# Direct placement of the last two groups' masked keys by Pool, ACT and DVE, and an earlier slot for the last output projection

A Trainium2 kernel in raw Bass, reviewed for correctness before it was run.

## The reference

~~~python
import numpy as np
import jax
import jax.numpy as jnp
def _softmax(x, axis=-1):
    return jax.nn.softmax(x, axis=axis)
def _gelu(x):
    return jax.nn.gelu(x, approximate=True)
def _silu(x):
    return jax.nn.silu(x)
def _sigmoid(x):
    return jax.nn.sigmoid(x)
def _layernorm(x, axis=-1, eps=1e-05):
    m = jnp.mean(x, axis=axis, keepdims=True)
    v = jnp.var(x, axis=axis, keepdims=True)
    return (x - m) / jnp.sqrt(v + eps)
def _scatter_add(tgt, idx, src, axis=0):
    return tgt.at[idx].add(src)
def _segment_sum(src, seg, n):
    return jax.ops.segment_sum(src, seg, n)
kernel_name = 'mk_cond_resid_d2_seqx_r8_08b205'
def setup_inputs(seed: int=0):
    np.random.seed(seed)
    _w = jnp.asarray
    def _rec_inputs():
        import jax
        import jax.numpy as jnp
        _rk = jax.random.key(seed)
        x = -0.0003929 + 0.9999 * jax.random.normal(jax.random.fold_in(_rk, 1), (128, 32, 256), jnp.float32)
        _lenS = 32 - jax.random.randint(jax.random.fold_in(_rk, 7), (128,), 0, max(1, 32 // 4) + 1, jnp.int32)
        _lenS2 = 32 - jax.random.randint(jax.random.fold_in(_rk, 8), (128,), 0, max(1, 32 // 4) + 1, jnp.int32)
        cond_2048 = 0.00782532 + 1.00527 * jax.random.normal(jax.random.fold_in(_rk, 11), (128, 256), jnp.float32)
        return (x, cond_2048)
    x, cond_2048 = _rec_inputs()
    def _L0_cond_setup():
        import jax, jax.numpy as jnp
        import numpy as np
        HEADS = 16
        EPS = 1e-06
        def _rms_norm(x, g):
            xf = x.astype(jnp.float32)
            y = xf * jax.lax.rsqrt(jnp.mean(xf * xf, axis=-1, keepdims=True) + EPS)
            return y.astype(x.dtype) * g
        key = jax.random.key(seed)
        ks = jax.random.split(key, 6)
        b, n, dim, emb_dim = (4, 256, 256, 256)
        d_head = dim // HEADS
        return {'x': jax.random.normal(ks[0], (b, n, dim), jnp.float32), 'emb': jax.random.normal(ks[1], (b, 1, emb_dim), jnp.float32), 'W_emb': jax.random.normal(ks[2], (emb_dim, 2 * dim), jnp.float32) * emb_dim ** (-0.5), 'b_emb': jnp.zeros((2 * dim,), jnp.float32), 'g_norm': jnp.ones((dim,), jnp.float32), 'W_qkv': jax.random.normal(ks[3], (dim, 3 * dim), jnp.float32) * dim ** (-0.5), 'g_q': jnp.ones((d_head,), jnp.float32), 'g_k': jnp.ones((d_head,), jnp.float32), 'W_out': jax.random.normal(ks[4], (dim, dim), jnp.float32) * dim ** (-0.5)}
    _L0_cond_all = _L0_cond_setup()
    _L0_cond_in = {k: v for k, v in _L0_cond_all.items() if k in ('W_emb', 'b_emb', 'g_norm', 'W_qkv', 'g_q', 'g_k', 'W_out')}
    del _L0_cond_all
    def _L1_cond_setup():
        import jax, jax.numpy as jnp
        import numpy as np
        B, T, D = (16, 128, 256)
        key = jax.random.key(seed)
        k0, k1, k2, k3 = jax.random.split(key, 4)
        scale = 1.0 / np.sqrt(D)
        return {'initial_state': jax.random.normal(k0, (B, D), jnp.float32), 'inputs': jax.random.normal(k1, (B, T, D), jnp.float32), 'W_ih': jax.random.normal(k2, (D, 3 * D), jnp.float32) * scale, 'W_hh': jax.random.normal(k3, (D, 3 * D), jnp.float32) * scale, 'b_ih': jnp.zeros((3 * D,), jnp.float32), 'b_hh': jnp.zeros((3 * D,), jnp.float32)}
    _L1_cond_all = _L1_cond_setup()
    _L1_cond_in = {k: v for k, v in _L1_cond_all.items() if k in ('W_ih', 'W_hh', 'b_ih', 'b_hh')}
    del _L1_cond_all
    return {'x': x, 'cond_2048': cond_2048, 'L0_cond_W_emb': _L0_cond_in['W_emb'], 'L0_cond_b_emb': _L0_cond_in['b_emb'], 'L0_cond_g_norm': _L0_cond_in['g_norm'], 'L0_cond_W_qkv': _L0_cond_in['W_qkv'], 'L0_cond_g_q': _L0_cond_in['g_q'], 'L0_cond_g_k': _L0_cond_in['g_k'], 'L0_cond_W_out': _L0_cond_in['W_out'], 'L1_cond_W_ih': _L1_cond_in['W_ih'], 'L1_cond_W_hh': _L1_cond_in['W_hh'], 'L1_cond_b_ih': _L1_cond_in['b_ih'], 'L1_cond_b_hh': _L1_cond_in['b_hh']}
def reference(x, cond_2048, L0_cond_W_emb, L0_cond_b_emb, L0_cond_g_norm, L0_cond_W_qkv, L0_cond_g_q, L0_cond_g_k, L0_cond_W_out, L1_cond_W_ih, L1_cond_W_hh, L1_cond_b_ih, L1_cond_b_hh):
    import jax
    import jax.numpy as jnp
    def _L0_cond_ref(x, emb, W_emb, b_emb, g_norm, W_qkv, g_q, g_k, W_out):
        import jax, jax.numpy as jnp
        import numpy as np
        HEADS = 16
        EPS = 1e-06
        def _rms_norm(x, g):
            xf = x.astype(jnp.float32)
            y = xf * jax.lax.rsqrt(jnp.mean(xf * xf, axis=-1, keepdims=True) + EPS)
            return y.astype(x.dtype) * g
        b, n, dim = x.shape
        h = HEADS
        d = dim // h
        scale_shift = emb @ W_emb + b_emb
        scale, shift = jnp.split(scale_shift, 2, axis=-1)
        xn = _rms_norm(x, g_norm) * (1.0 + scale) + shift
        qkv = xn @ W_qkv
        qkv = qkv.reshape(b, n, 3, h, d)
        q, k, v = jnp.moveaxis(qkv, 2, 0)
        q = jnp.swapaxes(q, 1, 2)
        k = jnp.swapaxes(k, 1, 2)
        v = jnp.swapaxes(v, 1, 2)
        q = _rms_norm(q, g_q)
        k = _rms_norm(k, g_k)
        logits = jnp.einsum('bhqd,bhkd->bhqk', q, k) * d ** (-0.5)
        attn = jax.nn.softmax(logits, axis=-1)
        o = jnp.einsum('bhqk,bhkd->bhqd', attn, v)
        o = jnp.swapaxes(o, 1, 2).reshape(b, n, dim)
        return o + o @ W_out
    def _L1_cond_ref(initial_state, inputs, W_ih, W_hh, b_ih, b_hh):
        import jax, jax.numpy as jnp
        import numpy as np
        B, T, D = (16, 128, 256)
        def cell(h, x):
            gi = x @ W_ih + b_ih
            gh = h @ W_hh + b_hh
            i_r, i_z, i_n = jnp.split(gi, 3, axis=-1)
            h_r, h_z, h_n = jnp.split(gh, 3, axis=-1)
            r = jax.nn.sigmoid(i_r + h_r)
            z = jax.nn.sigmoid(i_z + h_z)
            n = jnp.tanh(i_n + r * h_n)
            h_new = (1.0 - z) * n + z * h
            return (h_new, h_new)
        xs = jnp.swapaxes(inputs, 0, 1)
        _, hs = jax.lax.scan(cell, initial_state, xs)
        return jnp.swapaxes(hs, 0, 1)
    x = x + _L0_cond_ref(x, cond_2048[:, None, :], L0_cond_W_emb, L0_cond_b_emb, L0_cond_g_norm, L0_cond_W_qkv, L0_cond_g_q, L0_cond_g_k, L0_cond_W_out)
    x = x + _L1_cond_ref(cond_2048, x, L1_cond_W_ih, L1_cond_W_hh, L1_cond_b_ih, L1_cond_b_hh)
    return x
_drawn_inputs = setup_inputs
def setup_inputs(seed=0):
    import zlib
    import numpy as np
    out = dict(_drawn_inputs(seed))
    spreads = {'L0_cond_b_emb': (0.0, 0.1),
     'L0_cond_g_norm': (1.0, 0.2),
     'L0_cond_g_q': (1.0, 0.2),
     'L0_cond_g_k': (1.0, 0.2),
     'L1_cond_b_ih': (0.0, 0.318),
     'L1_cond_b_hh': (0.0, 0.46)}
    factors = {}
    for name, (base, spread) in spreads.items():
        noise = np.random.default_rng([zlib.crc32(name.encode()), seed]).standard_normal(out[name].shape)
        drawn = base * np.exp(spread * noise) if base else spread * noise
        out[name] = jnp.asarray(drawn.astype(out[name].dtype))
    for name, factor in factors.items():
        out[name] = (out[name] * factor).astype(out[name].dtype)
    return out
~~~

## The kernel before

This version passed the check below.

Parts that the change does not touch are left out, as marked.

~~~python
from contextlib import ExitStack
import concourse.bass as bass
from concourse import mybir
F32 = mybir.dt.float32
F32R = mybir.dt.float32r
ALU = mybir.AluOpType
ACT = mybir.ActivationFunctionType
AX_X = mybir.AxisListType.X
P = 128
B, T, D = 128, 32, 256
HEADS, DH = 16, 16
KC = D // P
GB = P // T
NG = B // GB
HC = HEADS // KC
PB = 32
NB = P // PB
KEY_STRIPS = ((0, 1), (1, 2), (3, 1))
BANK = 512
VW = DH + 1
RMS_EPS = 1e-6
SUM_SCALE_X = (4.0 / D) ** 0.5
SUM_SCALE_QK = (4.0 / DH) ** 0.5
LAG_QK = 3
PE_X2T, PE_V, PE_S, PE_PV, PE_QKT, PE_OUT, PE_XT, PE_QK = 11, 4, 7, 8, 5, 10, 2, 3
ACT_LN, ACT_V, ACT_X2T, ACT_QKT, ACT_EXP, ACT_SQX, ACT_SQK, ACT_OT, ACT_XN, ACT_XHAT = 1, 4, 11, 5, 7, 0, 3, 9, 2, 1
DVE_QKN, DVE_SS, DVE_OT, DVE_MAX, DVE_RCP, DVE_XMOD, DVE_RES, DVE_O, DVE_PT = 4, 3, 8, 6, 7, 1, 9, 7, 6
POOL_XN, POOL_KEYS, POOL_OT, POOL_XLO, POOL_NEWTON = 3, 6, 10, 3, 1
SP_V, SP_KEYS = 5, 6
UNROLL = 4
FIRST_NORMED = 4
FIRST_PAIR = 2
FIRST_LOOPED = 12
FIRST_SPREAD = 7
def adaptive_attention_gru(
    nc: bass.Bass, x, cond, w_emb, b_emb, g_norm, w_qkv, g_q, g_k, w_out, w_ih, w_hh, b_ih, b_hh, out,
):
    ctx = ExitStack()
    with ctx:
        def sb(name, shape, dt=F32):
            return ctx.enter_context(nc.sbuf_tensor(name, shape, dt))
        def bank(name):
            return ctx.enter_context(nc.psum_tensor(name, [P, BANK], F32))
        def sem(name):
            return ctx.enter_context(nc.semaphore(name))
        ident = sb("ident", [P, P])
        stage_w = sb("stage_w", [P, KC, 3 * D])
# ... lines 48 to 80 left out
        NS = 2 * HEADS + 1
# ... lines 82 to 92 left out
        KD, KM = 2 * 2 * 2 * D, 2 * 2 * D
# ... lines 94 to 124 left out
        p_s = ctx.enter_context(nc.psum_tensor("bank3", [P, 2 * BANK], F32))
# ... lines 126 to 178 left out
        xn_hi_ready = sem("xn_hi_ready")
        xn_lo_ready = sem("xn_lo_ready")
        qk_ps = sem("qk_ps")
        v_ps = sem("v_ps")
        sq_ready = sem("sq_ready")
        qkn_ready = sem("qkn_ready")
        v_ready = sem("v_ready")
        v_diag_ready = [sem("v_diag_ready0"), sem("v_diag_ready1")]
        qkT_ps = sem("qkT_ps")
        qkT_ready = sem("qkT_ready")
        k_masked_ready = sem("k_masked_ready")
        k_diag_ready = [sem("k_diag_ready0"), sem("k_diag_ready1")]
        scores_clear = sem("scores_clear")
        square_x_free = sem("square_x_free")
        xhat_free = sem("xhat_free")
        s_ps = sem("s_ps")
        max_ready = sem("max_ready")
        logits_ready = sem("logits_ready")
        probs_ready = sem("probs_ready")
        probsT_ready = sem("probsT_ready")
        o_ps = sem("o_ps")
        inv_ready = sem("inv_ready")
        o_ready = sem("o_ready")
        oT_ready = sem("oT_ready")
        oT_hi_ready = sem("oT_hi_ready")
# ... lines 204 to 218 left out
        pair_hi_ready = sem("pair_hi_ready")
        pair_lo_ready = sem("pair_lo_ready")
        yT_ready = sem("yT_ready")
        y_ready = sem("y_ready")
        last_sum = [sem(f"last_sum{c}") for c in range(KC)]
        last_y_ready = [sem(f"last_y_ready{c}") for c in range(KC)]
        out_done = [sem(f"out_done{s}") for s in range(4)]
        def group(base, u, lag, count=NG):
            g = base + (u - lag)
            if isinstance(g, int) and not 0 <= g < count:
                return None
            return g
        def later(g, n):
            return not isinstance(g, int) or g >= n
        def spread(g, slot, parts):
            return (g - slot) * (8 * parts) + 16 * parts
        def pipeline(eng, body, last):
            for i in range(FIRST_LOOPED):
                body(i - i % UNROLL, i % UNROLL)
            with eng.Fori(FIRST_LOOPED // UNROLL, NG // UNROLL) as q:
                for u in range(UNROLL):
                    body(q * UNROLL, u)
            for i in range(NG, last + 1):
                body(i - i % UNROLL, i % UNROLL)
        def turn_is(base, u, number):
            return isinstance(base, int) and base + u == number
        def capped(g, n):
            return min(g + n, NG) if isinstance(g, int) else g + n
        def norm_item(base, u, lag):
            n = group(base, u, lag, NG + LAG_QK)
            return None if isinstance(n, int) and n < LAG_QK else n
        def norm_columns(n):
            return 0, (NS - 1 if isinstance(n, int) and not FIRST_NORMED <= n < NG else NS)
        gru_banks = ((p_qkT, p_qk[0], p_qk[1], p_s[:, 0:BANK]), (p_vx2, p_s[:, BANK:2 * BANK], p_o, p_xTw))
        def gru_bank(pair_slot, chunk, part):
            return gru_banks[pair_slot][2 * chunk + part]
        def pair_index(base, n):
            return (base // 4) * 2 + n if isinstance(base, int) else turn[0] * 2 + n
        def has_pair(base, n):
            return not isinstance(base, int) or base // 2 + n < T // 2
# ... lines 259 to 270 left out
        R_COL, Z_COL, IN_COL, HN_COL = 0, 2 * B, 0, 2 * B
        block = ctx.enter_context(nc.Block())
        @block.sync
        def _(sp):
# ... lines 275 to 287 left out
            for row, gain in ((18, g_q), (19, g_k)):
                sp.dma_start(vec_rows[row:row + 1, :].rearrange("o (h d) -> o h d", d=DH),
                             gain.unsqueeze(0).unsqueeze(0).broadcast_to([1, HC, DH])).then_inc(vec_loaded, 16)
            load_x(FIRST_PAIR, 4, x_loaded[0])
            sp.wait_ge(qk_loaded[0], 16)
# ... lines 293 to 299 left out
            sp.wait_ge(ones_ready, 2)
            def place_values(v, slot, place):
                sp.wait_ge(v_ready, v + 1)
                for b in range(GB):
                    rows = slice(T * b, T * b + T)
                    sp.dma_start(v_diag[rows, place, b, :, :].rearrange("p h f -> p (h f)"),
                                 v_rows[rows, slot, :, :].rearrange("p h f -> p (h f)"))\
                      .then_inc(v_diag_ready[slot], 16)
            def place_keys(g, slot):
                sp.wait_ge(k_masked_ready, g + 1)
                for i, (first, count) in enumerate(KEY_STRIPS):
                    rows = slice(PB * first, PB * (first + count))
                    sp.dma_start(k_diag[rows, slot, i % 2, :, :, :].rearrange("p r j k -> p (r j k)"),
                                 k_masked[rows, slot, :, :].rearrange("p r f -> p (r f)"))\
                      .then_inc(k_diag_ready[slot], 16)
            def body(base, u):
                v = group(base, u, SP_V)
                if v is not None:
                    place_values(v, (u - SP_V) % 2, (u - SP_V) % 4)
                g = group(base, u, SP_KEYS)
                if g is not None:
                    place_keys(g, (u - SP_KEYS) % 2)
                if turn_is(base, u, SP_V):
                    load_x(4 * FIRST_SPREAD, NG, x_loaded[FIRST_SPREAD])
            pipeline(sp, body, NG - 1 + max(SP_V, SP_KEYS))
            out_blocks = out.rearrange("(j q) t (c i a) -> i q c j t a", q=PB, c=KC, a=PB)
            sp.wait_ge(x2T_ready, NG)
            def store(t, s, c):
                for i in range(NB):
                    sp.dma_start(out_blocks[i, :, c, :, t, :],
                                 y_out[PB * i:PB * i + PB, s, c, :].rearrange("p (j a) -> p j a", a=PB))\
                      .then_inc(out_done[s], 16)
            with sp.Fori(0, T // 4 - 1) as q:
# ... lines 333 to 343 left out
            for i in range(NB // 2):
                sp.dma_start(out_blocks[i, :, 1, :, T - 1, :],
                             y_out[PB * i:PB * i + PB, 3, 1, :].rearrange("p (j a) -> p j a", a=PB))\
                  .then_inc(out_done[3], 16)
            for done in out_done:
                sp.wait_ge(done, 16 * KC * NB * (T // 4))
        @block.gpsimd
        def _(pool):
# ... lines 352 to 354 left out
                               pattern=[[-1, P]], channel_multiplier=1).then_inc(ident_ready, 1)
            pool.memset(x_in[:, :, D:D + 1], (4.0 * RMS_EPS) ** 0.5 / SUM_SCALE_X).then_inc(eps_ready, 1)
            def mask_keys(k, slot):
                pool.wait_ge(qkT_ready, k + 1)
                if later(k, 2):
                    pool.wait_ge(k_diag_ready[slot], spread(k - 2, slot, len(KEY_STRIPS)))
                if isinstance(k, int) and k == 0:
                    pool.wait_ge(vec_ready, 3)
                pool.tensor_tensor(k_masked[:, slot, :, :],
                                   qkT[:, slot, D:2 * D].unsqueeze(1).broadcast_to([P, 2, D]),
                                   gqk_parity[:, :].unsqueeze(2).broadcast_to([P, 2, D]),
                                   ALU.mult).then_inc(k_masked_ready, 1)
            def shift(g, slot):
                pool.wait_ge(xmod_ready, g + 1)
                if isinstance(g, int) and g == 0:
                    pool.wait_ge(mod_ready, 1)
                if later(g, 2):
                    pool.wait_ge(xn_lo_ready, g - 1)
                pool.tensor_tensor(xn[:, slot, :].rearrange("p (c b t) -> p c b t", c=KC, b=GB),
                                   xmod[:, slot, :].rearrange("p (c b t) -> p c b t", c=KC, b=GB),
                                   mod_shift[:, :, g, :].unsqueeze(3).broadcast_to([P, KC, GB, T]),
                                   ALU.add).then_inc(xn_ready, 1)
            def attention_low_part(o, slot):
                pool.wait_ge(oT_hi_ready, o + 1)
                if later(o, 2):
# ... lines 380 to 390 left out
            def newton(n, nslot):
                lo, hi = norm_columns(n)
                y0, a, b = rs0[:, nslot, lo:hi], newton_a[:, nslot, lo:hi], newton_b[:, nslot, lo:hi]
                pool.wait_ge(rs0_ready, n + 1)
                pool.tensor_tensor(a, y0, y0, ALU.mult).then_inc(newton_step, 1)
                pool.wait_ge(newton_step, 3 * n + 1)
                pool.tensor_tensor(b, a, ss[:, nslot, lo:hi], ALU.mult).then_inc(newton_step, 1)
                pool.wait_ge(newton_step, 3 * n + 2)
                pool.tensor_tensor(a, threes[:, lo:hi], b, ALU.subtract).then_inc(newton_step, 1)
                pool.wait_ge(newton_step, 3 * n + 3)
                pool.tensor_tensor(rs[:, nslot, lo:hi], a, y0, ALU.mult).then_inc(rs_ready, 1)
            def body(base, u):
                g = group(base, u, POOL_XN)
                if g is not None:
                    shift(g, (u - POOL_XN) % 2)
                k = group(base, u, POOL_KEYS)
                if k is not None:
                    mask_keys(k, (u - POOL_KEYS) % 2)
                o = group(base, u, POOL_OT)
                if o is not None:
                    attention_low_part(o, (u - POOL_OT) % 2)
                g = group(base, u, POOL_XLO)
                if g is not None:
                    input_low_part(g, (u - POOL_XLO) % 2)
                if turn_is(base, u, POOL_XLO):
                    second_norms()
                n = norm_item(base, u, POOL_NEWTON)
                if n is not None:
                    newton(n, (u - POOL_NEWTON) % 2)
            pool.memset(threes[:, :], 3.0).then_inc(threes_ready, 1)
# ... lines 421 to 425 left out
            def second_norms():
                second = [norm_first[:, i, FIRST_PAIR:FIRST_NORMED] for i in range(7)]
                pool.wait_ge(rs0_ready, LAG_QK)
                pool.tensor_tensor(second[4], second[3], second[3], ALU.mult).then_inc(newton_step, LAG_QK)
                pool.wait_ge(newton_step, LAG_QK)
                pool.tensor_tensor(second[5], second[4], second[0], ALU.mult).then_inc(newton_step, LAG_QK)
                pool.wait_ge(newton_step, 2 * LAG_QK)
                pool.tensor_tensor(second[4], threes[:, 0:FIRST_PAIR], second[5], ALU.subtract)\
                    .then_inc(newton_step, LAG_QK)
                pool.wait_ge(newton_step, 3 * LAG_QK)
                pool.tensor_tensor(second[6], second[4], second[3], ALU.mult).then_inc(rs_ready, LAG_QK)
            pipeline(pool, body, NG - 1 + POOL_OT)
            pool.wait_ge(x2T_ready, NG)
            def split_pair(u, slot):
                pool.wait_ge(pair_hi_ready, u + 1)
# ... lines 441 to 444 left out
            def step(base, s):
                t = base + s
                for c in range(KC):
                    pool.wait_ge(z_ready[c], t + 1)
                    pool.tensor_tensor(zh[:, c, :], z_g[:, c, :], h[:, (s + 1) % 2, c, :],
                                       ALU.mult).then_inc(zh_ready[c], 1)
                if isinstance(t, int) and t == T - 1:
                    return
# ... lines 453 to 463 left out
        def _(act):
# ... lines 465 to 512 left out
            def roots(n, nslot):
# ... lines 514 to 519 left out
                act.activation(rs0[:, nslot, lo:hi], ln_ms[:, nslot, lo:hi], ACT.Exp,
                               scale=-0.5).then_inc(rs0_ready, 1)
            def values(v, slot):
                act.wait_ge(v_ps, v + 1)
                if later(v, 4):
                    act.wait_ge(o_ps, v - 3)
                if later(v, 2):
                    act.wait_ge(v_diag_ready[slot], spread(v - 2, slot, GB))
                act.copy(v_rows[:, slot, :, 0:DH], p_v.rearrange("p (h d) -> p h d", h=HEADS)).then_inc(v_ready, 1)
            def result(d):
                act.wait_ge(x2T_ps, d + 1)
                act.copy(x2T[:, :].rearrange("p (c t g b) -> p c t g b", c=KC, t=T, b=GB)[:, :, :, d, :],
                         p_x2T.rearrange("p (c b t) -> p c t b", c=KC, b=GB)).then_inc(x2T_ready, 1)
            def queries_keys(g, slot):
                act.wait_ge(qkT_ps, g + 1)
                if later(g, 2):
                    act.wait_ge(k_masked_ready, g - 1)
                    act.wait_ge(s_ps, g - 1)
                act.copy(qkT[:, slot, :], p_qkT[:, :]).then_inc(qkT_ready, 1)
            def exponentials(g, slot):
                act.wait_ge(logits_ready, g + 1)
                act.activation(logits[:, slot, :], logits[:, slot, :], ACT.Exp).then_inc(probs_ready, 1)
            def input_squares(n, nslot):
                if isinstance(n, int):
                    if n % 4 == 0:
                        act.wait_ge(x_loaded[n // 4], 16)
                    if n == FIRST_LOOPED - 1:
                        for loaded in x_loaded[FIRST_LOOPED // 4:]:
                            act.wait_ge(loaded, 16)
                act.wait_ge(ssx_ready, n)
                act.wait_ge(rs_ready, n - 1)
                act.sem_inc(square_x_free, 1)
                act.activation(square_x[:, :], x_in[:, n, :], ACT.Square, scale=SUM_SCALE_X,
                               accum_out=ss[:, nslot, NS - 1:NS]).then_inc(ssx_ready, 1)
            def query_key_squares(g, slot):
                act.wait_ge(qk_ps, g + 1)
                if isinstance(g, int) and g == 0:
                    act.wait_ge(eps_ready, 2)
                act.activation(square_qk[:, :, 0:DH], p_qk[slot][:, :].rearrange("p (h d) -> p h d", d=DH), ACT.Square,
                               scale=SUM_SCALE_QK).then_inc(sq_ready, 1)
            def attention_high_part(g, slot):
                act.wait_ge(oT_ready, g + 1)
# ... lines 562 to 570 left out
            def scaled_input(n, slot):
                first = isinstance(n, int) and n < FIRST_NORMED
                if first and n < FIRST_PAIR:
                    act.wait_ge(first_norm, 6)
                else:
                    act.wait_ge(rs_ready, LAG_QK if first else n + 1)
                if later(n, 2):
                    act.wait_ge(xT_ps, n - 1)
                act.sem_inc(xhat_free, 1)
                act.activation(xhat[:, slot, :], x_in[:, n, 0:D], ACT.Copy,
                               scale=norm_first[:, 6, n:n + 1] if first else rs[:, slot, NS - 1:NS])\
                   .then_inc(xhat_ready, 1)
            def body(base, u):
                n = norm_item(base, u, ACT_LN)
                if n is not None:
                    roots(n, (u - ACT_LN) % 2)
                v = group(base, u, ACT_V)
                if v is not None:
                    values(v, (u - ACT_V) % 2)
                d = group(base, u, ACT_X2T)
                if d is not None:
                    result(d)
                if turn_is(base, u, NG + ACT_QKT):
                    gate_weights()
                g = group(base, u, ACT_QKT)
                if g is not None:
                    queries_keys(g, (u - ACT_QKT) % 2)
                g = group(base, u, ACT_EXP)
                if g is not None:
                    exponentials(g, (u - ACT_EXP) % 2)
                n = group(base, u, ACT_SQX)
                if n is not None and later(n, FIRST_NORMED):
                    input_squares(n, (u - ACT_SQX) % 2)
                g = group(base, u, ACT_SQK)
                if g is not None:
                    query_key_squares(g, (u - ACT_SQK) % 2)
                g = group(base, u, ACT_OT)
                if g is not None:
                    attention_high_part(g, (u - ACT_OT) % 2)
                m = group(base, u, ACT_XN)
                if m is not None:
                    input_high_part(m, (u - ACT_XN) % 2)
                n = group(base, u, ACT_XHAT)
                if n is not None and not turn_is(base, u, ACT_XHAT + 1):
                    scaled_input(n, (u - ACT_XHAT) % 2)
                if turn_is(base, u, ACT_XHAT):
                    scaled_input(1, 1)
                    projection_weights(1)
                    second_norms()
                for i in range(2 * KC):
                    if turn_is(base, u, FIRST_LOOPED - 2 * KC + i):
                        load_gate_weights(i)
                if turn_is(base, u, ACT_XN):
                    value_weights()
            pipeline(act, body, NG - 1 + ACT_X2T)
            act.wait_ge(x2T_ready, NG)
            def split_pair(u, slot):
                act.copy(pair_hi[:, slot, :, :], x2T_pair(u)).then_inc(pair_hi_ready, 1)
# ... lines 629 to 632 left out
            def step(base, s):
                t = base + s
                pair_slot, e = s // 2, s % 2
                for c in range(KC):
# ... lines 637 to 643 left out
                    act.activation(omz[:, c, :], z_in, ACT.Sigmoid, bias=bneg[:, KC + c:KC + c + 1],
                                   scale=-1.0).then_inc(omz_ready[c], 1)
                    act.wait_ge(npre_ready[c], t + 1)
                    act.activation(n_g[:, c, :], npre[:, c, :], ACT.Tanh,
# ... lines 648 to 658 left out
        def _(dve):
# ... lines 660 to 668 left out
            dve.wait_ge(first_norm, 2)
            dve.tensor_tensor(first[4], first[3], first[3], ALU.mult).then_inc(first_norm, 1)
            dve.wait_ge(first_norm, 3)
            dve.tensor_tensor(first[5], first[4], first[0], ALU.mult).then_inc(first_norm, 1)
            dve.wait_ge(first_norm, 4)
            dve.tensor_tensor(first[4], threes[:, 0:FIRST_PAIR], first[5], ALU.subtract).then_inc(first_norm, 1)
            dve.wait_ge(first_norm, 5)
            dve.tensor_tensor(first[6], first[4], first[3], ALU.mult).then_inc(first_norm, 1)
            def modulation():
                dve.wait_ge(vec_cols_ready, 1)
# ... lines 679 to 686 left out
            def shifts_and_gains():
# ... lines 688 to 694 left out
                dve.scalar_tensor_tensor(out=gqk[:, :], in0=gq_col, scalar=DH ** -0.5, in1=gk_col,
                                         op0=ALU.mult, op1=ALU.mult).then_inc(vec_ready, 1)
                dve.wait_ge(parity_step, 2)
                dve.wait_ge(vec_ready, 2)
                dve.tensor_scalar(gqk_parity[:, :], parity[:, :], gqk[:, 0:1], None, ALU.mult).then_inc(vec_ready, 1)
            def projection_weights(c):
                dve.wait_ge(wqk_hi_ready, c + 1)
# ... lines 702 to 719 left out
            def gru_biases():
                dve.tensor_tensor(bsum[:, :], bih[:, 0:2 * KC], bhh[:, 0:2 * KC], ALU.add).then_inc(gru_bias, 1)
                dve.wait_ge(gru_bias, 1)
                dve.tensor_scalar(bneg[:, :], bsum[:, :], -1.0, None, ALU.mult).then_inc(gru_bias_ready, 1)
            def gate_weights(c):
                dve.wait_ge(wih_hi_ready, 1)
                dve.tensor_tensor(wih_lo[:, c, :], stage_w[:, c, :], wih_hi[:, c, :].bitcast(F32),
                                  ALU.subtract).then_inc(wih_ready, 1)
            def normalized(g, slot, nslot):
# ... lines 729 to 731 left out
                dve.tensor_tensor(qkn[:, slot, :].rearrange("p (h d) -> p h d", d=DH),
                                  p_qk[slot][:, :].rearrange("p (h d) -> p h d", d=DH),
                                  rs[:, nslot, 0:2 * HEADS].unsqueeze(2).broadcast_to([P, 2 * HEADS, DH]),
                                  ALU.mult).then_inc(qkn_ready, 1)
            def sums_of_squares(g, nslot):
                dve.wait_ge(sq_ready, g + 1)
                dve.tensor_reduce(ss[:, nslot, 0:2 * HEADS], square_qk[:, :, :],
                                  AX_X, ALU.add).then_inc(ssqk_ready, 1)
            def attention_transposed(o, slot):
                dve.wait_ge(o_ready, o + 1)
                if later(o, 2):
                    dve.wait_ge(oT_lo_ready, o - 1)
                dve.transpose(oT[:, slot, :], o_sb[:, slot, :]).then_inc(oT_ready, 1)
            def maxima(g, slot):
                dve.wait_ge(s_ps, g + 1)
                dve.tensor_reduce(row_max[:, slot, :].rearrange("p (i h) -> p i h", i=2), s_heads, AX_X,
                                  ALU.max).then_inc(max_ready, 1)
            def shifted_scores(g, slot):
                dve.wait_ge(max_ready, g + 1)
                if later(g, 2):
                    dve.wait_ge(probsT_ready, g - 1)
                dve.tensor_tensor(logits[:, slot, :].rearrange("p (i h k) -> p i h k", i=2, k=T), s_heads,
                                  row_max[:, slot, :].rearrange("p (i h) -> p i h", i=2).unsqueeze(3)
                                  .broadcast_to([P, 2, HEADS // 2, T]),
                                  ALU.subtract).then_inc(logits_ready, 1)
            o_heads = p_o[:, 0:GB * HEADS // 4 * VW].rearrange("p (n f) -> p n f", f=VW)
# ... lines 758 to 760 left out
            def attention_output(o, slot):
                dve.wait_ge(inv_ready, o + 1)
                dve.tensor_tensor(o_sb[:, slot, :].rearrange("p (n d) -> p n d", d=DH), o_heads[:, :, 0:DH],
                                  inv_sum[:, slot, :].unsqueeze(2).broadcast_to([P, HEADS, DH]),
                                  ALU.mult).then_inc(o_ready, 1)
            def modulated(g, slot):
                dve.wait_ge(xT_ps, g + 1)
                if isinstance(g, int) and g == 0:
                    dve.wait_ge(scale_ready, 1)
                if later(g, 2):
                    dve.wait_ge(xn_ready, g - 1)
                dve.tensor_tensor(xmod[:, slot, :].rearrange("p (c b t) -> p c b t", c=KC, b=GB),
                                  p_xT.rearrange("p (c b t) -> p c b t", c=KC, b=GB),
                                  mod_scale[:, :, g, :].unsqueeze(3).broadcast_to([P, KC, GB, T]),
                                  ALU.mult).then_inc(xmod_ready, 1)
            def residual(o, slot):
                dve.wait_ge(w_ps, o + 1)
# ... lines 778 to 781 left out
                dve.wait_ge(probs_ready, g + 1)
                if later(g, 2):
                    dve.wait_ge(o_ps, g - 1)
                dve.transpose(probsT[:, slot, :, :].rearrange("p h q -> p (h q)"), logits[:, slot, :])\
                   .then_inc(probsT_ready, 1)
            def body(base, u):
                g = group(base, u, DVE_QKN)
                if g is not None:
                    normalized(g, (u - DVE_QKN) % 2, (u - DVE_QKN + LAG_QK) % 2)
                g = group(base, u, DVE_SS)
                if g is not None:
                    sums_of_squares(g, u % 2)
                o = group(base, u, DVE_OT)
                if o is not None:
                    attention_transposed(o, (u - DVE_OT) % 2)
                g = group(base, u, DVE_MAX)
                if g is not None:
                    maxima(g, (u - DVE_MAX) % 2)
                    shifted_scores(g, (u - DVE_MAX) % 2)
                o = group(base, u, DVE_RCP)
                if o is not None:
                    reciprocals(o, (u - DVE_RCP) % 2)
                g = group(base, u, DVE_XMOD)
                if g is not None:
                    modulated(g, (u - DVE_XMOD) % 2)
                o = group(base, u, DVE_RES)
                if o is not None:
                    residual(o, (u - DVE_RES) % 2)
                if turn_is(base, u, NG - 2 + DVE_RES):
                    gate_weights(0)
                if turn_is(base, u, NG - 1 + DVE_RES):
                    gate_weights(1)
                o = group(base, u, DVE_O)
# ... lines 815 to 817 left out
                if g is not None:
                    probs_transposed(g, (u - DVE_PT) % 2)
                if turn_is(base, u, 0):
                    modulation()
                if turn_is(base, u, DVE_XMOD):
# ... lines 823 to 847 left out
            def step(base, s):
                t = base + s
                pair_slot, e = s // 2, s % 2
                for c in range(KC):
                    xnh = gru_bank(pair_slot, c, 1)
                    dve.wait_ge(r_ready[c], t + 1)
                    dve.scalar_tensor_tensor(out=rh[:, c, :], in0=xnh[:, HN_COL:HN_COL + B],
                                             scalar=bhh[:, 2 * KC + c:2 * KC + c + 1], in1=r_g[:, c, :],
                                             op0=ALU.add, op1=ALU.mult).then_inc(rh_ready[c], 1)
                    dve.wait_ge(rh_ready[c], t + 1)
                    dve.tensor_tensor(npre[:, c, :], xnh[:, IN_COL + e * B:IN_COL + e * B + B], rh[:, c, :],
# ... lines 859 to 861 left out
                    dve.wait_ge(n_ready[c], t + 1)
                    dve.tensor_tensor(zn[:, c, :], omz[:, c, :], n_g[:, c, :], ALU.mult).then_inc(zn_ready[c], 1)
                    dve.wait_ge(zn_ready[c], t + 1)
                    dve.wait_ge(zh_ready[c], t + 1)
# ... lines 866 to 872 left out
        def _(pe):
            def products(dst, hi, lo, whi, wlo, start=True):
# ... lines 875 to 878 left out
                return last
            def keep_busy(tile, count):
                for _ in range(count):
                    pe.transpose(tile[:, 0:P], ident[:, :], ident[:, :])
# ... lines 883 to 937 left out
            def first_query_key_products():
                terms = [(xn_hi, wqkv_hi), (xn_hi, wqkv_lo), (xn_lo, wqkv_hi)]
                ready = [((xn_hi_ready, 1), (wqk_hi_ready, KC)), ((wqk_ready, KC),), ((xn_lo_ready, 1),)]
                for i, (x_part, w_part) in enumerate(terms):
                    for signal, count in ready[i]:
                        pe.wait_ge(signal, count)
                    for c in range(KC):
                        last = pe.matmul(p_qk[0][:, :], x_part[:, 0, c * P:c * P + P], w_part[:, c, 0:2 * D],
# ... lines 946 to 976 left out
                    pe.wait_ge(x2T_ready, d)
                for c in range(KC):
                    last = pe.transpose(p_x2T[:, c * P:c * P + P], x2[:, slot, c * P:c * P + P], ident[:, :])
                last.then_inc(x2T_ps, 1)
            def query_key_transposes(g, slot):
                pe.wait_ge(qkn_ready, g + 1)
                if later(g, 1):
                    pe.wait_ge(qkT_ready, g)
                for m in range(2 * KC):
                    last = pe.transpose(p_qkT[:, m * P:m * P + P], qkn[:, slot, m * P:m * P + P], ident[:, :])
                last.then_inc(qkT_ps, 1)
            def scores(g, slot):
                pe.wait_ge(k_diag_ready[slot], spread(g, slot, len(KEY_STRIPS)))
                if later(g, 1):
                    pe.wait_ge(logits_ready, g)
                pe.sem_inc(scores_clear, 1)
                for c in range(KC):
                    for b in range(GB):
                        for i in range(2):
                            rows = slice(2 * PB * i, 2 * PB * i + 2 * PB)
                            last = pe.matmul(s_tiles[i][T * b:T * b + T, c * P:c * P + P]
                                             .rearrange("p (r n k) -> p n r k", r=2, k=T),
                                             qkT[rows, slot, c * P + T * b:c * P + T * b + T],
                                             k_diag[rows, slot, :, :, GB * c + b, :], start=True, stop=True)
                last.then_inc(s_ps, 1)
            def attention_products(g, slot, place):
                pe.wait_ge(probsT_ready, g + 1)
                pe.wait_ge(v_diag_ready[slot], spread(g, slot, GB))
                if later(g, 1):
                    pe.wait_ge(o_ready, g)
                for hq in range(HEADS // 4):
                    for j in range(4):
# ... lines 1009 to 1011 left out
                        dst = p_o[32 * j:32 * j + 32, 0:GB * HEADS // 4 * VW]\
                            .rearrange("p (b n f) -> p b n f", b=GB, f=VW)[:, :, hq, :]
                        last = pe.matmul(dst, probsT[:, slot, column, :], v_diag[:, place, :, head, :],
                                         start=True, stop=True)
                last.then_inc(o_ps, 1)
            def output_projection(g, slot):
                pe.wait_ge(oT_lo_ready, g + 1)
                pe.wait_ge(xmod_ready, capped(g, PE_OUT - PE_XT))
                if isinstance(g, int) and g == 0:
                    pe.wait_ge(wo_ready, 1)
                if later(g, 1):
# ... lines 1023 to 1025 left out
                         [wo_hi[:, c, :] for c in range(KC)], [wo_lo[:, c, :] for c in range(KC)])\
                    .then_inc(w_ps, 1)
            def first_state_gates(c, k):
                pe.wait_ge(hh_loaded, 16 * KC)
                pe.wait_ge(qkT_ready, NG)
                pe.wait_ge(qkn_ready, NG)
                if c == 1:
                    pe.wait_ge(logits_ready, NG)
                state_gates(0, c, k, opens=True)
            def body(base, u):
                if turn_is(base, u, PE_QK):
                    keep_busy(p_qk[1], 5)
                d = group(base, u, PE_X2T)
                if d is not None:
                    result_transposes(d, (u - PE_X2T) % 2)
                g = group(base, u, PE_V)
                if g is not None:
                    value_projection(g, (u - PE_V) % 2)
                g = group(base, u, PE_S)
                if g is not None:
                    scores(g, (u - PE_S) % 2)
                g = group(base, u, PE_PV)
                if g is not None:
                    attention_products(g, (u - PE_PV) % 2, (u - PE_PV) % 4)
                g = group(base, u, PE_QKT)
                if g is not None:
                    query_key_transposes(g, (u - PE_QKT) % 2)
                g = group(base, u, PE_OUT)
                if g is not None:
                    output_projection(g, (u - PE_OUT) % 2)
                g = group(base, u, PE_XT)
                if g is not None:
                    input_transposes(g, (u - PE_XT) % 2)
                if turn_is(base, u, PE_QK):
                    keep_busy(p_qk[1], 9)
                g = group(base, u, PE_QK)
                if g is not None:
                    query_key_products(g, (u - PE_QK) % 2)
                for i, (c, k) in enumerate(((0, 0), (0, 1), (1, 0), (1, 1))):
                    if turn_is(base, u, NG - 1 + PE_QKT + i):
                        first_state_gates(c, k)
                if turn_is(base, u, NG - 1 + PE_OUT):
                    unread_products(1, 6)
            def unread_products(slot, count):
                for i in range(count):
                    pe.matmul(p_o[:, 0:P], oT_hi[:, slot, (i % KC) * P:(i % KC) * P + P], wo_hi[:, i % KC, 0:P],
                              start=True, stop=True)
            pipeline(pe, body, NG - 1 + PE_X2T)
            unread_products(1, 6)
            keep_busy(p_o, 7)
            pe.wait_ge(x2T_ready, NG)
            pe.wait_ge(wih_ready, KC)
            for c in range(KC):
# ... lines 1079 to 1098 left out
_INS = ['x', 'cond_2048', 'L0_cond_W_emb', 'L0_cond_b_emb', 'L0_cond_g_norm', 'L0_cond_W_qkv', 'L0_cond_g_q',
        'L0_cond_g_k', 'L0_cond_W_out', 'L1_cond_W_ih', 'L1_cond_W_hh', 'L1_cond_b_ih', 'L1_cond_b_hh']
_OUTS = [((B, T, D), 'float32')]
def kernel(**inputs):
# ... lines 1103 to 1108 left out
    for name in _INS:
        a = _np.ascontiguousarray(inputs[name])
        arrays[f"in_{name}_dram"] = a
        args.append(nc.dram_tensor(f"in_{name}_dram", a.shape, _mybir.dt.from_np(a.dtype), kind="ExternalInput").ap())
    for i, (shape, dtype) in enumerate(_OUTS):
        dt = _mybir.dt.from_np(_np.dtype(dtype))
        args.append(nc.dram_tensor(f"out_{i}_dram", shape, dt, kind="ExternalOutput").ap())
# ... lines 1116 to 1119 left out
~~~

## The change

For the last two batch groups, the masked keys no longer go through `k_masked` and three SP DMAs. Pool, ACT and DVE each multiply their own 32-partition strips of `qkT` by `gqk_parity` straight into `k_diag`, which removes the fixed DMA latency from the drain of the pipeline. PE learns that the strips are in place from the new semaphore `direct_keys`, five increments per group. The last output projection also moves to the front of its PE turn, so that the residual and the recurrence can start sooner.

~~~diff
--- before.py
+++ after.py
@@ -31,8 +31,9 @@
 FIRST_NORMED = 4
 FIRST_PAIR = 2
 FIRST_LOOPED = 12
 FIRST_SPREAD = 7
+FIRST_DIRECT = NG - 2
 def adaptive_attention_gru(
     nc: bass.Bass, x, cond, w_emb, b_emb, g_norm, w_qkv, g_q, g_k, w_out, w_ih, w_hh, b_ih, b_hh, out,
 ):
     ctx = ExitStack()
@@ -187,8 +188,9 @@
         qkT_ps = sem("qkT_ps")
         qkT_ready = sem("qkT_ready")
         k_masked_ready = sem("k_masked_ready")
         k_diag_ready = [sem("k_diag_ready0"), sem("k_diag_ready1")]
+        direct_keys = sem("direct_keys")
         scores_clear = sem("scores_clear")
         square_x_free = sem("square_x_free")
         xhat_free = sem("xhat_free")
         s_ps = sem("s_ps")
@@ -227,8 +229,14 @@
             g = base + (u - lag)
             if isinstance(g, int) and not 0 <= g < count:
                 return None
             return g
+        def direct(g):
+            return isinstance(g, int) and g >= FIRST_DIRECT
+        def strip_keys(slot, first, count, r=slice(0, 2)):
+            rows = slice(PB * first, PB * first + PB * count)
+            return (rows, k_diag[rows, slot, first in (1, 2), r, :, :].rearrange("p r j k -> p r (j k)"),
+                    qkT[rows, slot, D:2 * D])
         def later(g, n):
             return not isinstance(g, int) or g >= n
         def spread(g, slot, parts):
             return (g - slot) * (8 * parts) + 16 * parts
@@ -316,9 +324,9 @@
                 v = group(base, u, SP_V)
                 if v is not None:
                     place_values(v, (u - SP_V) % 2, (u - SP_V) % 4)
                 g = group(base, u, SP_KEYS)
-                if g is not None:
+                if g is not None and not direct(g):
                     place_keys(g, (u - SP_KEYS) % 2)
                 if turn_is(base, u, SP_V):
                     load_x(4 * FIRST_SPREAD, NG, x_loaded[FIRST_SPREAD])
             pipeline(sp, body, NG - 1 + max(SP_V, SP_KEYS))
@@ -363,8 +371,14 @@
                 pool.tensor_tensor(k_masked[:, slot, :, :],
                                    qkT[:, slot, D:2 * D].unsqueeze(1).broadcast_to([P, 2, D]),
                                    gqk_parity[:, :].unsqueeze(2).broadcast_to([P, 2, D]),
                                    ALU.mult).then_inc(k_masked_ready, 1)
+            def direct_strips(k, slot):
+                rows, place, keys = strip_keys(slot, 0, 1)
+                pool.wait_ge(qkT_ready, k + 1)
+                pool.tensor_tensor(place, keys.unsqueeze(1).broadcast_to([PB, 2, D]),
+                                   gqk_parity[rows, :].unsqueeze(2).broadcast_to([PB, 2, D]),
+                                   ALU.mult).then_inc(direct_keys, 1)
             def shift(g, slot):
                 pool.wait_ge(xmod_ready, g + 1)
                 if isinstance(g, int) and g == 0:
                     pool.wait_ge(mod_ready, 1)
@@ -404,9 +418,12 @@
                 if g is not None:
                     shift(g, (u - POOL_XN) % 2)
                 k = group(base, u, POOL_KEYS)
                 if k is not None:
-                    mask_keys(k, (u - POOL_KEYS) % 2)
+                    if direct(k):
+                        direct_strips(k, (u - POOL_KEYS) % 2)
+                    else:
+                        mask_keys(k, (u - POOL_KEYS) % 2)
                 o = group(base, u, POOL_OT)
                 if o is not None:
                     attention_low_part(o, (u - POOL_OT) % 2)
                 g = group(base, u, POOL_XLO)
@@ -535,8 +552,14 @@
                 if later(g, 2):
                     act.wait_ge(k_masked_ready, g - 1)
                     act.wait_ge(s_ps, g - 1)
                 act.copy(qkT[:, slot, :], p_qkT[:, :]).then_inc(qkT_ready, 1)
+            def direct_strips(k, slot):
+                act.wait_ge(qkT_ready, k + 1)
+                for r in range(2):
+                    rows, place, keys = strip_keys(slot, 3, 1, slice(r, r + 1))
+                    act.activation(place[:, 0, :], keys, ACT.Copy, scale=gqk_parity[rows, r:r + 1])\
+                       .then_inc(direct_keys, 1)
             def exponentials(g, slot):
                 act.wait_ge(logits_ready, g + 1)
                 act.activation(logits[:, slot, :], logits[:, slot, :], ACT.Exp).then_inc(probs_ready, 1)
             def input_squares(n, nslot):
@@ -594,8 +617,11 @@
                     gate_weights()
                 g = group(base, u, ACT_QKT)
                 if g is not None:
                     queries_keys(g, (u - ACT_QKT) % 2)
+                k = group(base, u, POOL_KEYS)
+                if k is not None and direct(k):
+                    direct_strips(k, (u - POOL_KEYS) % 2)
                 g = group(base, u, ACT_EXP)
                 if g is not None:
                     exponentials(g, (u - ACT_EXP) % 2)
                 n = group(base, u, ACT_SQX)
@@ -741,8 +767,15 @@
                 dve.wait_ge(o_ready, o + 1)
                 if later(o, 2):
                     dve.wait_ge(oT_lo_ready, o - 1)
                 dve.transpose(oT[:, slot, :], o_sb[:, slot, :]).then_inc(oT_ready, 1)
+            def direct_strips(k, slot):
+                dve.wait_ge(qkT_ready, k + 1)
+                for first in (1, 2):
+                    rows, place, keys = strip_keys(slot, first, 1)
+                    dve.tensor_tensor(place, keys.unsqueeze(1).broadcast_to([PB, 2, D]),
+                                      gqk_parity[rows, :].unsqueeze(2).broadcast_to([PB, 2, D]),
+                                      ALU.mult).then_inc(direct_keys, 1)
             def maxima(g, slot):
                 dve.wait_ge(s_ps, g + 1)
                 dve.tensor_reduce(row_max[:, slot, :].rearrange("p (i h) -> p i h", i=2), s_heads, AX_X,
                                   ALU.max).then_inc(max_ready, 1)
@@ -790,8 +823,11 @@
                     normalized(g, (u - DVE_QKN) % 2, (u - DVE_QKN + LAG_QK) % 2)
                 g = group(base, u, DVE_SS)
                 if g is not None:
                     sums_of_squares(g, u % 2)
+                k = group(base, u, POOL_KEYS)
+                if k is not None and direct(k):
+                    direct_strips(k, (u - POOL_KEYS) % 2)
                 o = group(base, u, DVE_OT)
                 if o is not None:
                     attention_transposed(o, (u - DVE_OT) % 2)
                 g = group(base, u, DVE_MAX)
@@ -985,9 +1021,12 @@
                 for m in range(2 * KC):
                     last = pe.transpose(p_qkT[:, m * P:m * P + P], qkn[:, slot, m * P:m * P + P], ident[:, :])
                 last.then_inc(qkT_ps, 1)
             def scores(g, slot):
-                pe.wait_ge(k_diag_ready[slot], spread(g, slot, len(KEY_STRIPS)))
+                if direct(g):
+                    pe.wait_ge(direct_keys, 5 * (g - FIRST_DIRECT + 1))
+                else:
+                    pe.wait_ge(k_diag_ready[slot], spread(g, slot, len(KEY_STRIPS)))
                 if later(g, 1):
                     pe.wait_ge(logits_ready, g)
                 pe.sem_inc(scores_clear, 1)
                 for c in range(KC):
@@ -1034,8 +1073,11 @@
                 state_gates(0, c, k, opens=True)
             def body(base, u):
                 if turn_is(base, u, PE_QK):
                     keep_busy(p_qk[1], 5)
+                last_output = turn_is(base, u, NG - 1 + PE_OUT)
+                if last_output:
+                    output_projection(NG - 1, (u - PE_OUT) % 2)
                 d = group(base, u, PE_X2T)
                 if d is not None:
                     result_transposes(d, (u - PE_X2T) % 2)
                 g = group(base, u, PE_V)
@@ -1050,9 +1092,9 @@
                 g = group(base, u, PE_QKT)
                 if g is not None:
                     query_key_transposes(g, (u - PE_QKT) % 2)
                 g = group(base, u, PE_OUT)
-                if g is not None:
+                if g is not None and not last_output:
                     output_projection(g, (u - PE_OUT) % 2)
                 g = group(base, u, PE_XT)
                 if g is not None:
                     input_transposes(g, (u - PE_XT) % 2)
~~~

## The check

The check is the build for the chip, then a run in the instruction-level simulator with its race detector on. The run must end, and the outputs must be finite and agree with the reference within bounds. The ways it can end:

A. it passes
B. a data race: two accesses to the same memory (SBUF, PSUM or DRAM) that nothing orders, a PSUM bank conflict among them
C. a semaphore race: a wait that different increments can meet, or an increment or clear that is not ordered with a wait and can change what the wait sees
D. deadlock or hang: instructions wait on each other for ever, whether the build finds the cycle, the simulator stops, or the run times out
E. NaN or inf turns up in an output or on the way
F. wrong values: finite, but they differ from the reference by more than the check allows
G. a read of memory that was never written or still holds another tile's data, or an access out of bounds
H. the build refuses the kernel: no space, an operand or instruction that the hardware rules do not allow, or a check of the builder such as low-precision accumulation
I. the chip stops the program with an error

## The review, before the run

**Which trips change.** NG is 32, so `FIRST_DIRECT` is 30. Groups 30 and 31 reach the key stage at turns 36 and 37, both in the unrolled tail where the group is an int. Inside `Fori`, `direct(g)` is False, and the largest group there is 25. SP, Pool, ACT, DVE and PE therefore agree on which groups are direct.

**Layout: safe.** Strips 0 and 3 go to place 0, strips 1 and 2 to place 1, the same as `i % 2` over `KEY_STRIPS`. `(j k)` is 8 × 32 = 256 columns, matching `qkT[rows, slot, D:2 * D]`. ACT covers the two `r` halves with one parity column each. Every operand starts at the same partition (0, 32, 64 or 96) and spans 32. The bool index should act as 0 or 1.

**Reuse of `k_diag[slot]`: safe.** Each writer waits `qkT_ready >= k + 1`. The ACT copy behind that increment waited `s_ps >= k - 1`, so `scores(k-2)` has finished, and so have the DMAs it waited for.

**Reuse of `qkT`: safe.** `k_masked_ready` now stops at 30, and the largest visible wait is `g - 1` = 30, for g = 31. Nothing overwrites the slots of groups 30 and 31 in the visible code.

**`gqk_parity`: safe.** It is ordered through Pool's wait on `vec_ready` for group 0 and the long chain after it.

**Moved output projection: safe.** `output_projection(31)` needs Pool turn 41, ACT turn 40 and DVE turn 39. None of these needs `result_transposes(30)`. No cycle appears in the visible waits.

**`direct_keys`: least trust.** Each group adds Pool 1, ACT 2 and DVE 2. PE waits `5 * (g - FIRST_DIRECT + 1)`, which is 5 for group 30 and 10 for group 31. The value 5 identifies group 30 only if no increment of group 31 can arrive before all five of group 30.

- Pool's strip for group 31 waits only for `qkT_ready >= 32`.
- That comes from `queries_keys(31)` in ACT turn 36, which needs `qkT_ps` 32, `k_masked_ready` 30 and `s_ps` 30. The transposes of group 31 are in PE turn 36, before `scores(30)` in turn 37.
- So neither `scores(30)` nor DVE's group 30 strips come before Pool's group 31 increment.
- ACT's group 31 increments follow `result(26)` and `gate_weights()`. In the visible code these are not ordered after DVE's group 30 strips either.
- DVE's own group 31 strips are ordered, since `maxima(30)` before them waits for `s_ps` 31.

A legal count is Pool30 + ACT30 ×2 + Pool31 + DVE30 first strip = 5. PE passes while DVE still writes partitions 64–95 of `k_diag`. Pool30 + ACT30 ×2 + Pool31 + one ACT31 also gives 5, with no DVE strip at all.

PE's other wait, `logits_ready >= 30`, comes from DVE turn 35, before `direct_strips(30)`, so it does not close the gap.

The timing is plausible. Before its group 30 strips, DVE must run `residual(26)`, `attention_output(28)` and `probs_transposed(29)`. Pool moves to group 31 right after `attention_low_part(26)`, on which that residual depends through PE.

The DMA path avoids this with `k_diag_ready[slot]`: the next increment on the same semaphore is two groups later and follows `scores(g)` through `s_ps`. One `direct_keys` for both slots drops that separation. The wait for 10 is sound, because it needs every increment.

The detector should object to the wait for 5, which different increments can meet. The unordered strip read behind it could instead be reported as a data race.

**Numerics: safe.** The products are the same, and the DMA copy was exact.

Chances: A 0.12, B 0.14, C 0.65, D 0.03, E 0.005, F 0.01, G 0.01, H 0.03, I 0.005.

Forecast: C

## The result

The version failed with a semaphore race.

~~~text
SemaphoreRace: PE (I-3915) waits for semaphore $170 direct_keys >= 5, which can be met by Activation (I-1659) (incremented it to 2), Activation (I-1660) (incremented it to 3), Pool (I-870) (incremented it to 4), Activation (I-1671) (incremented it to 5) and also by Activation (I-1659) (incremented it to 2), Activation (I-1660) (incremented it to 3), DVE (I-2369) (incremented it to 7), DVE (I-2370) (incremented it to 8): on hardware the wait may pass after either.
~~~

## The repair

A later version passed the same check. Against the failing version:

~~~diff
--- before.py
+++ after.py
@@ -183,19 +183,19 @@
         v_ps = sem("v_ps")
         sq_ready = sem("sq_ready")
         qkn_ready = sem("qkn_ready")
         v_ready = sem("v_ready")
         v_diag_ready = [sem("v_diag_ready0"), sem("v_diag_ready1")]
         qkT_ps = sem("qkT_ps")
         qkT_ready = sem("qkT_ready")
         k_masked_ready = sem("k_masked_ready")
         k_diag_ready = [sem("k_diag_ready0"), sem("k_diag_ready1")]
-        direct_keys = sem("direct_keys")
+        direct_keys = [sem(f"direct_keys{i}") for i in range(2)]
         scores_clear = sem("scores_clear")
         square_x_free = sem("square_x_free")
         xhat_free = sem("xhat_free")
         s_ps = sem("s_ps")
         max_ready = sem("max_ready")
         logits_ready = sem("logits_ready")
         probs_ready = sem("probs_ready")
         probsT_ready = sem("probsT_ready")
         o_ps = sem("o_ps")
@@ -371,19 +371,19 @@
                 pool.tensor_tensor(k_masked[:, slot, :, :],
                                    qkT[:, slot, D:2 * D].unsqueeze(1).broadcast_to([P, 2, D]),
                                    gqk_parity[:, :].unsqueeze(2).broadcast_to([P, 2, D]),
                                    ALU.mult).then_inc(k_masked_ready, 1)
             def direct_strips(k, slot):
                 rows, place, keys = strip_keys(slot, 0, 1)
                 pool.wait_ge(qkT_ready, k + 1)
                 pool.tensor_tensor(place, keys.unsqueeze(1).broadcast_to([PB, 2, D]),
                                    gqk_parity[rows, :].unsqueeze(2).broadcast_to([PB, 2, D]),
-                                   ALU.mult).then_inc(direct_keys, 1)
+                                   ALU.mult).then_inc(direct_keys[slot], 1)
             def shift(g, slot):
                 pool.wait_ge(xmod_ready, g + 1)
                 if isinstance(g, int) and g == 0:
                     pool.wait_ge(mod_ready, 1)
                 if later(g, 2):
                     pool.wait_ge(xn_lo_ready, g - 1)
                 pool.tensor_tensor(xn[:, slot, :].rearrange("p (c b t) -> p c b t", c=KC, b=GB),
                                    xmod[:, slot, :].rearrange("p (c b t) -> p c b t", c=KC, b=GB),
                                    mod_shift[:, :, g, :].unsqueeze(3).broadcast_to([P, KC, GB, T]),
@@ -552,19 +552,19 @@
                 if later(g, 2):
                     act.wait_ge(k_masked_ready, g - 1)
                     act.wait_ge(s_ps, g - 1)
                 act.copy(qkT[:, slot, :], p_qkT[:, :]).then_inc(qkT_ready, 1)
             def direct_strips(k, slot):
                 act.wait_ge(qkT_ready, k + 1)
                 for r in range(2):
                     rows, place, keys = strip_keys(slot, 3, 1, slice(r, r + 1))
                     act.activation(place[:, 0, :], keys, ACT.Copy, scale=gqk_parity[rows, r:r + 1])\
-                       .then_inc(direct_keys, 1)
+                       .then_inc(direct_keys[slot], 1)
             def exponentials(g, slot):
                 act.wait_ge(logits_ready, g + 1)
                 act.activation(logits[:, slot, :], logits[:, slot, :], ACT.Exp).then_inc(probs_ready, 1)
             def input_squares(n, nslot):
                 if isinstance(n, int):
                     if n % 4 == 0:
                         act.wait_ge(x_loaded[n // 4], 16)
                     if n == FIRST_LOOPED - 1:
                         for loaded in x_loaded[FIRST_LOOPED // 4:]:
@@ -768,19 +768,19 @@
                 if later(o, 2):
                     dve.wait_ge(oT_lo_ready, o - 1)
                 dve.transpose(oT[:, slot, :], o_sb[:, slot, :]).then_inc(oT_ready, 1)
             def direct_strips(k, slot):
                 dve.wait_ge(qkT_ready, k + 1)
                 for first in (1, 2):
                     rows, place, keys = strip_keys(slot, first, 1)
                     dve.tensor_tensor(place, keys.unsqueeze(1).broadcast_to([PB, 2, D]),
                                       gqk_parity[rows, :].unsqueeze(2).broadcast_to([PB, 2, D]),
-                                      ALU.mult).then_inc(direct_keys, 1)
+                                      ALU.mult).then_inc(direct_keys[slot], 1)
             def maxima(g, slot):
                 dve.wait_ge(s_ps, g + 1)
                 dve.tensor_reduce(row_max[:, slot, :].rearrange("p (i h) -> p i h", i=2), s_heads, AX_X,
                                   ALU.max).then_inc(max_ready, 1)
             def shifted_scores(g, slot):
                 dve.wait_ge(max_ready, g + 1)
                 if later(g, 2):
                     dve.wait_ge(probsT_ready, g - 1)
                 dve.tensor_tensor(logits[:, slot, :].rearrange("p (i h k) -> p i h k", i=2, k=T), s_heads,
@@ -1017,19 +1017,19 @@
             def query_key_transposes(g, slot):
                 pe.wait_ge(qkn_ready, g + 1)
                 if later(g, 1):
                     pe.wait_ge(qkT_ready, g)
                 for m in range(2 * KC):
                     last = pe.transpose(p_qkT[:, m * P:m * P + P], qkn[:, slot, m * P:m * P + P], ident[:, :])
                 last.then_inc(qkT_ps, 1)
             def scores(g, slot):
                 if direct(g):
-                    pe.wait_ge(direct_keys, 5 * (g - FIRST_DIRECT + 1))
+                    pe.wait_ge(direct_keys[slot], 5)
                 else:
                     pe.wait_ge(k_diag_ready[slot], spread(g, slot, len(KEY_STRIPS)))
                 if later(g, 1):
                     pe.wait_ge(logits_ready, g)
                 pe.sem_inc(scores_clear, 1)
                 for c in range(KC):
                     for b in range(GB):
                         for i in range(2):
                             rows = slice(2 * PB * i, 2 * PB * i + 2 * PB)
~~~

## Why

**The lines.** Three engines increment one semaphore for both direct groups. Each `direct_strips` ends in `.then_inc(direct_keys, 1)`: once on Pool, twice on ACT and twice on DVE. PE waits with `pe.wait_ge(direct_keys, 5 * (g - FIRST_DIRECT + 1))`. NG is 128 / 4 = 32 and `FIRST_DIRECT` is 30, so the wait is 5 for group 30 and 10 for group 31. A wait for 5 proves that group 30 is complete only if no increment of group 31 can arrive among the first five.

**Why group 31 can arrive early.** Keys run at lag 6, so groups 30 and 31 fall in turns 36 and 37. `scores(30)` is in PE turn 37. Pool's strip for group 31 waits only for `qkT_ready >= 32`. That is raised by `queries_keys(31)` in ACT turn 36, from transposes in PE turn 36. Nothing there depends on DVE's strips for group 30 or on `scores(30)`. ACT's strips for group 31 also follow work that, as far as it is printed, waits for neither. DVE alone is held back: between its two groups, `maxima(30)` waits for `s_ps` 31.

**The message, counted out.** Ten increments exist: Pool 2, ACT 4, DVE 4. The wait for 5 occurs once, so I-3915 is group 30's.

- I-1659 and I-1660 (to 2 and 3) have adjacent numbers and come before I-1671 on the same engine. They fit ACT's pair for group 30, and I-1671 (to 5) fits ACT's first for group 31.
- I-2369 and I-2370 (to 7 and 8) fit DVE's pair for group 30.
- Each list has four entries, so each leaves at least one increment unlisted. The increment to 1 is in neither list; it fits as Pool's for group 30 and completes both. I-870 (to 4) is then Pool's for group 31.

The first list is then Pool30, two ACT30, Pool31 and ACT31, which is five with no DVE strip. The second is the intended five. In the reported order the fifth increment came before both DVE strips of group 30.

**The repair.** The declaration becomes `direct_keys = [sem(f"direct_keys{i}") for i in range(2)]`. The three producers increment `direct_keys[slot]`, and PE does `pe.wait_ge(direct_keys[slot], 5)`. Group 30 uses slot 0 and group 31 slot 1, on the producers and on PE alike. Each semaphore receives five increments in the whole kernel, so 5 needs all of them.

This is a cure and not only a way to quiet the check. PE can no longer pass before DVE's strips for group 30 have completed, so the unordered read of `k_diag` is closed as well. The constant 5 holds because each slot has only one direct group. An earlier `FIRST_DIRECT` would need a count that grows per slot (not run).

**What has nothing to do with it.** The repair leaves `strip_keys`, the `direct` test, the skipped `place_keys` and the moved `output_projection(NG - 1, ...)` as they were, and that version passed.

**Not settled.** The printout does not tie instruction numbers to groups; the assignment above rests on counting and program order. It does not show whether PE was already at the wait when the count reached 5, or whether any output was wrong in that run.

## On a chip

Yes, it can do harm. By the code, PE may read `k_diag[:, 0]` while partitions 32–95 still hold the keys of group 28, or while DVE is writing them, which would give finite but wrong scores for group 30 with nothing in the kernel to catch it. This rests on the code and on the Trainium skill's overview page, which says that engines run in parallel, are ordered only by semaphores, and that unsynchronised access to the same memory is a real hazard; no chip run is shown.

## The review in hindsight

The forecast was right. The deciding step was to ask whether 5 identifies group 30, and to trace what Pool's next increment waits for: "Pool's strip for group 31 waits only for `qkT_ready >= 32`."

The review then wrote out the combination "Pool30 + ACT30 ×2 + Pool31 + one ACT31 also gives 5, with no DVE strip at all". That matches the tool's first list as counted out above.

It checked the engines separately: it found DVE ordered through `maxima(30)`, and Pool and ACT not. It also ruled out the other wait in `scores(30)`, by placing `logits_ready >= 30` in DVE turn 35. The comparison with `k_diag_ready[slot]` pointed to the form that the repair took. It left open whether the detector would report the wait or the read behind it; the tool reported the wait.

## What to carry to other kernels

When several engines increment one semaphore and a wait names a running total, list every increment that can arrive before that wait passes, and include the next item's increments from the engines that run ahead. An intermediate total stands for one item if every increment of a later item is ordered after all the increments that the total is meant to count. The DMA skill page gives the same rule for transfers: one semaphore per in-flight slot, not one per stream. A semaphore whose total equals the wait, as in the repair, needs no such ordering argument.
